# A change to a kernel

A Trainium2 kernel in raw Bass. Each change is traced through the code before it is run; then its result is given, and at the end why.

## The inputs

From the reference program:

~~~python
kernel_name = 'mk_early_fusion_d1_tok_img1024_r4_d589b7'
~~~

The reference program's inputs, by name, type and shape:

~~~text
x: float32 [32, 96, 96, 3]
txt: float32 [32, 128, 256]
L0_tok_W: float32 [256, 768]
L0_tok_b: float32 [256]
L0_attn_W_Q: float32 [256, 256]
L0_attn_W_K: float32 [256, 256]
L0_attn_W_V: float32 [256, 256]
L0_ffn_g_info: float32 [12, 2, 256]
L0_ffn_W_qkv: float32 [256, 768]
L0_ffn_W_proj: float32 [256, 256]
L0_ffn_b_proj: float32 [256]
~~~

## The kernel

This version passes the check below. Parts that the changes do not touch are left out, as marked.

~~~python
from contextlib import ExitStack
import concourse.bass as bass
from concourse import mybir
F32 = mybir.dt.float32
F16 = mybir.dt.float16
ALU = mybir.AluOpType
ACT = mybir.ActivationFunctionType
AX_X = mybir.AxisListType.X
B, D = 32, 256
NTOK, NTXT = 36, 128
T = NTOK + NTXT
PATCH = 768
H, DH, REG = 16, 16, 5
P = 128
TAIL = T - P
GAP = 64
PT = GAP + TAIL
NPAIR = B // 2
TQ = T + REG
QTAIL = TQ - P
KC = D // P
NE = B * NTOK // P
KE = PATCH // P
# ... lines 24 to 27 left out
KPAD = 192
# ... lines 29 to 32 left out
def need(eng, sem, count):
    if not isinstance(count, int) or count > 0:
        eng.wait_ge(sem, count)
def upto(count, most):
    return min(count, most) if isinstance(count, int) else count
def run_steps(eng, stages, first, loop_from, loop_to, last, unroll):
    def one(step, t, u):
        for lag, total, emit in stages:
            if t is None:
                n = step - lag
                if 0 <= n < total:
                    emit(n, n % unroll, n // unroll)
            else:
                emit(t * unroll + (u - lag), (u - lag) % unroll, t + (u - lag) // unroll)
    for step in range(first, loop_from):
        one(step, None, 0)
    with eng.Fori(loop_from // unroll, loop_to // unroll) as t:
        for u in range(unroll):
            one(None, t, u)
    for step in range(loop_to, last):
        one(step, None, 0)
def fusion_program(nc, xt, txt, w_tok, b_tok, a_wqt, a_wkt, a_wv, f_wqkv, f_wqt, f_g, f_wp, f_bp, consts, consts16, out):
# ... lines 55 to 61 left out
    with ExitStack() as whole:
# ... lines 63 to 69 left out
        wv2 = sb("wv2", [P, KC, D])
        wp = sb("wp", [P, KC, D])
        bp = sb("bp", [P, D])
        ident = con[:, C_ID:C_ID + P]
# ... lines 74 to 77 left out
def first_phase(nc, keep, scratch, xt, txt, w_tok, b_tok, a_wqt, a_wkt, a_wv, f_wqkv, f_wqt, f_g, f_wp, f_bp, consts):
    con, ident16, ident, h0, ht, x2t, wv2, wp, bp = keep
    with ExitStack() as ctx:
# ... lines 81 to 141 left out
        with nc.Block() as block:
            @block.sync
            def _(sp):
# ... lines 145 to 149 left out
                for dst, src in ((wqt, a_wqt), (wkt, a_wkt), (wv, a_wv)):
                    sp.dma_start(dst[:, :, :], src).then_inc(ld_w1, 16)
                sp.dma_start(wqk2[:, :, :], f_wqkv[:, :, 0:2 * D]).then_inc(ld_w2, 16)
                sp.dma_start(wv2[:, :, :], f_wqkv[:, :, 2 * D:3 * D]).then_inc(ld_w2, 16)
                sp.dma_start(wqt2[:, :, :], f_wqt).then_inc(ld_w2, 16)
                sp.dma_start(gcol[:, :], f_g).then_inc(ld_w2, 16)
                sp.dma_start(wp[:, :, :], f_wp).then_inc(ld_w2, 16)
# ... lines 157 to 176 left out
                def store_q(n, k, half):
                    sp.wait_ge(s["q_dup"], 2 * n + 2)
                    for i, src in enumerate((qh, ql)):
                        for c in range(KC):
                            dst = scratch["q"][c * 8:c * 8 + 8, i, :, :, :].rearrange("h d b t -> h d (b t)")
                            sp.dma_start(dst[:, :, bass.ds(n * 2 * TQ, 2 * TQ)],
                                         src[k][:, c, :, :].rearrange("p b t -> p (b t)")).then_inc(st_q[k], 16)
                def store_k(n, k, half):
                    sp.wait_ge(s["k_lo"], n + 1)
                    for i, src in enumerate((kh, kl)):
                        for c in range(KC):
                            dst = scratch["k"][c * 8:c * 8 + 8, i, :, :, :].rearrange("h d b t -> h d (b t)")
                            sp.dma_start(dst[:, :, bass.ds(n * 2 * T, 2 * T)], src[k][:, c, :]).then_inc(st_k[k], 16)
                def store_sim(n, k, half):
                    sp.wait_ge(s["sim_evac"], n + 1)
                    sp.sem_inc(s["sp_turn"], 1)
                    for i in range(2):
                        sp.dma_start(scratch["sim"][i, :, bass.ds(n * 2 * T, 2 * T)],
                                     ss[k][32 * (1 - i):32 * (1 - i) + H, :]).then_inc(st_s[k], 16)
                run_steps(sp, [(-1, NPAIR, load_h), (4, NPAIR, store_q), (4, NPAIR, store_k), (4, NPAIR, store_sim)],
                          -1, 6, 14, NS, 2)
                for j in range(2):
                    sp.wait_ge(st_q[j], 64 * NPAIR // 2)
                    sp.wait_ge(st_k[j], 64 * NPAIR // 2)
                    sp.wait_ge(st_s[j], 32 * NPAIR // 2)
            @block.gpsimd
            def _(pool):
# ... lines 204 to 211 left out
                def rstd(mv, ve, rs, i):
                    def emit(n, k, half):
                        pool.wait_ge(s[f"mv{i}_done"], (n + 1) * 3)
                        pool.sem_inc(s["pool_turn"], 1)
                        pool.tensor_scalar(ve[:, :], mv[:, :, 1], EPS, 1.0, ALU.add, ALU.mult).then_inc(s[f"ve{i}_done"], 1)
                        pool.wait_ge(s[f"ve{i}_done"], n + 1)
                        pool.tensor_tensor(rs[:, :], ve[:, :], mhalf[:, :], ALU.pow).then_inc(s[f"rs{i}_done"], 1)
                        pool.wait_ge(s[f"rs{i}_done"], n + 1)
                    return emit
                def register_copies(n, k, half):
                    pool.wait_ge(s["q_lo"], n + 1)
                    pool.sem_inc(s["pool_turn"], 1)
                    for i, t in enumerate((qh[k], ql[k])):
                        t3 = t[:, :, :, :].rearrange("p c b t -> p (c b) t")
                        pool.tensor_copy(t3[:, :, T:TQ], t3[:, :, 0:REG]).then_inc(s["q_dup"], 1)
                        pool.wait_ge(s["q_dup"], 2 * n + i + 1)
                        pool.sem_inc(s["pool_turn"], 1)
# ... lines 229 to 231 left out
            def _(pe):
                pe.wait_ge(ld_w0, 48)
                for n in range(NE):
# ... lines 235 to 237 left out
                    for c in range(KE):
                        mm = pe.matmul(pP[:, n % 2, 0:D], xi[n % 3][:, c, :], wt[:, c, :], start=(c == 0), stop=(c == KE - 1))
                    mm.then_inc(s["e_done"], 1)
                pe.wait_ge(ld_w1, 48)
                for i in range(KC):
                    for c in range(KC):
                        mm = pe.matmul(pV[:, 0, i * D:(i + 1) * D], wqt[:, c, i * P:(i + 1) * P], wkt[:, c, :],
                                       start=(c == 0), stop=(c == KC - 1))
                mm.then_inc(s["wqk_done"], 1)
# ... lines 247 to 249 left out
                for i in range(KC):
                    for c in range(KC):
                        mm = pe.matmul(pS[:, i * H:(i + 1) * H], wqt2[:, c, i * P:(i + 1) * P], gblk[:, c, :],
                                       start=(c == 0), stop=(c == KC - 1))
                mm.then_inc(s["wg_done"], 1)
# ... lines 255 to 257 left out
                def transpose_in(x, done):
                    for c in range(KC):
                        for j in range(3):
                            w = PT if j == 2 else P
                            mm = pe.transpose(pT[:, c, j * P:j * P + w], x[0:w, j, c * P:(c + 1) * P], ident[0:w, 0:w])
                    mm.then_inc(s[done], 1)
                def t1(n, k, half):
                    pe.wait_ge(s["x1_ready"], 3 * n + 3)
                    need(pe, s["x2t_ready"], (n - 2) * 2)
                    transpose_in(x1, "t1_done")
                def t2(n, k, half):
                    pe.wait_ge(s["x2_ready"], 3 * n + 3)
                    need(pe, s["x1t_ready"], upto((n + 3) * 2, 2 * NPAIR))
                    transpose_in(x2, "t2_done")
                def qproj(n, k, half):
                    pe.wait_ge(s["x1t_ready"], (n + 1) * 2)
                    need(pe, s["k_lo"], n - 2)
                    for m in range(KC):
                        for c in range(KC):
                            mm = pe.matmul(pP[:, m, 0:2 * T], wqk[:, c, m * P:(m + 1) * P],
                                           x1t[k][:, c, :, :].rearrange("p b t -> p (b t)"), start=(c == 0), stop=(c == KC - 1))
                    mm.then_inc(s["qt_done"], 1)
                def rows_by(lhs, rhs, done):
                    for b in range(2):
                        for c in range(KC):
                            pe.matmul(pV[:, 0, b * D:(b + 1) * D], lhs(b, c, 0, P), rhs(c), start=(c == 0), stop=(c == KC - 1))
                    for b in range(2):
                        w = GAP if b == 0 else TAIL
                        for c in range(KC):
                            mm = pe.matmul(pV[GAP * b:GAP * b + w, 1, 0:D], lhs(b, c, P, w), rhs(c), start=(c == 0), stop=(c == KC - 1))
                    mm.then_inc(s[done], 1)
                def vproj(n, k, half):
                    need(pe, s["h1_done"], (n - 1) * 3)
                    flat = x1t[k][:, :, :, :].rearrange("p c b t -> p c (b t)")
                    rows_by(lambda b, c, t, w: flat[:, c, b * T + t:b * T + t + w], lambda c: wv[:, c, :], "v_done")
                def scores(n, k, half):
                    pe.wait_ge(s["qt_ready"], n + 1)
                    need(pe, s["sm_done"], 3 * n)
                    flat = x1t[k][:, :, :, :].rearrange("p c b t -> p c (b t)")
                    for b in range(2):
# ... lines 298 to 300 left out
                    for b in range(2):
                        w = GAP if b == 0 else TAIL
                        for c in range(KC):
                            mm = pe.matmul(pS[GAP * b:GAP * b + w, 2 * P:2 * P + T], qt[:, c, b * T + P:b * T + P + w],
                                           flat[:, c, b * T:b * T + T], start=(c == 0), stop=(c == KC - 1))
                    mm.then_inc(s["s_done"], 1)
                def ptrans(n, k, half):
                    pe.wait_ge(s["p_ready"], 5 * n + 5)
                    need(pe, s["sim_evac"], n - 1)
                    for b in range(2):
                        pe.transpose(pR[:, b * P:(b + 1) * P], p0[:, b, :], ident)
                    pe.transpose(pR[:, 2 * P:2 * P + PT], p2[0:PT, 0:P], ident[0:PT, 0:PT])
                    pe.transpose(pR[0:PT, 2 * P + PT:2 * P + 2 * PT], p2[0:PT, P:P + PT], ident[0:PT, 0:PT]).then_inc(s["pt_done"], 1)
                def context(n, k, half):
                    pe.wait_ge(s["pts_ready"], (n + 1) * 2)
                    need(pe, s["v_ready"], upto((n + 2) * 2, 2 * NPAIR))
                    for b in range(2):
                        pe.matmul(pV[:, 0, b * D:(b + 1) * D], pts[:, b * P:(b + 1) * P], v0[k][:, b, :], start=True, stop=True)
                    for b in range(2):
                        w = GAP if b == 0 else TAIL
                        pe.matmul(pV[GAP * b:GAP * b + w, 1, 0:D], pts[:, 2 * P + GAP * b:2 * P + GAP * b + w], v0[k][:, b, :],
                                  start=True, stop=False, skip_group_check=True)
                    pe.matmul(pV[0:PT, 1, 0:D], ptt[0:PT, :], vt[k][0:PT, :], start=False, stop=True,
                              skip_group_check=True).then_inc(s["pv_done"], 1)
                def qk_columns(n, col, done):
                    for m in range(KC):
                        for c in range(KC):
                            mm = pe.matmul(pP[:, m, 0:2 * T], wqk2[:, c, col + m * P:col + (m + 1) * P],
                                           x2t[:, c, bass.ds(n * 2 * T, 2 * T)], start=(c == 0), stop=(c == KC - 1))
                    mm.then_inc(s[done], 1)
                def qcols(n, k, half):
                    pe.wait_ge(s["x2t_ready"], (n + 1) * 2)
                    need(pe, s["qt_ready"], upto(n + 3, NPAIR))
                    qk_columns(n, 0, "q_done")
                def kcols(n, k, half):
                    pe.wait_ge(s["q_lo"], n + 1)
                    qk_columns(n, D, "k_done")
                def simparts(n, k, half):
                    pe.wait_ge(s["q_hi"], 2 * n + 2)
                    need(pe, s["pts_ready"], upto((n + 2) * 2, 2 * NPAIR))
                    for c in range(KC):
                        pe.matmul(pR[32:64, 0:2 * T], con[:, C_OB + 32 * c:C_OB + 32 * c + 32], qsq[:, c, :],
                                  start=(c == 0), stop=(c == KC - 1), skip_group_check=True)
# ... lines 344 to 351 stand in the diff
                act.wait_ge(s["wqk_done"], 1)
                nc.scalar.activation(wqk[:, :, :].rearrange("p c d -> p (c d)"), pV[:, 0, :], ACT.Copy, scale=1.0 / 16.0).then_inc(s["wqk_ready"], 1)
                def exps(n, k, half):
                    act.wait_ge(s["nm_ready"], n + 1)
                    need(act, s["pt_done"], n)
# ... lines 357 to 359 left out
                    nc.scalar.activation(p2[0:PT, 0:P], sm[0:PT, 2 * P:3 * P], ACT.Exp, bias=nm[0:PT, 2:3],
                                         accum_out=su[0:PT, 2:3]).then_inc(s["p_ready"], 1)
                    for b in range(2):
                        r = slice(GAP * b, GAP * b + (GAP if b == 0 else TAIL))
                        nc.scalar.activation(p2[r, P + GAP * b:P + GAP * b + TAIL], sm[r, 3 * P:2 * P + T], ACT.Exp, bias=nm[r, 2:3],
                                             accum_out=su[r, 3:4]).then_inc(s["p_ready"], 1)
                def qt_copy(n, k, half):
                    act.wait_ge(s["qt_done"], n + 1)
                    need(act, s["s_done"], n)
                    nc.scalar.activation(qt[:, :, :], pP[:, :, 0:2 * T], ACT.Copy).then_inc(s["qt_ready"], 1)
                def v_copy(n, k, half):
                    act.wait_ge(s["v_done"], n + 1)
                    nc.scalar.activation(v0[k][:, :, :].rearrange("p b d -> p (b d)"), pV[:, 0, :], ACT.Copy).then_inc(s["v_ready"], 1)
                    nc.scalar.activation(vt[k][0:PT, :], pV[0:PT, 1, 0:D], ACT.Copy).then_inc(s["v_ready"], 1)
                def x1t_copy(n, k, half):
                    act.wait_ge(s["t1_done"], n + 1)
                    need(act, s["s_done"], n - 1)
                    nc.scalar.activation(x1t[k][:, :, :, 0:P], pT[:, :, 0:2 * P].rearrange("p c (b t) -> p c b t", b=2),
                                         ACT.Copy).then_inc(s["x1t_ready"], 1)
                    nc.scalar.activation(x1t[k][:, :, :, P:T],
                                         pT[:, :, 2 * P:3 * P].rearrange("p c (b t) -> p c b t", b=2)[:, :, :, 0:TAIL],
                                         ACT.Copy).then_inc(s["x1t_ready"], 1)
                def q_high(n, k, half):
                    act.wait_ge(s["q_done"], n + 1)
                    need(act, st_q[k], half * 64)
                    need(act, s["sim_done"], n)
                    q4 = pP[:, :, 0:2 * T].rearrange("p c (b t) -> p c b t", b=2)
                    nc.scalar.activation(qsq[:, :, :], pP[:, :, 0:2 * T], ACT.Square).then_inc(s["q_hi"], 1)
                    nc.scalar.activation(qh[k][:, :, :, 0:T], q4, ACT.Copy, scale=0.25).then_inc(s["q_hi"], 1)
                def k_high(n, k, half):
                    act.wait_ge(s["k_done"], n + 1)
                    need(act, st_k[k], half * 64)
                    nc.scalar.activation(kh[k][:, :, :], pP[:, :, 0:2 * T], ACT.Copy).then_inc(s["k_hi"], 1)
                def sim_copy(n, k, half):
# ... lines 394 to 400 stand in the diff
                dve.wait_ge(ld_w0, 48)
                dve.tensor_copy(ident16[:, :], ident).then_inc(s["id16_ready"], 1)
                for n in range(NE):
                    dve.wait_ge(s["e_done"], n + 1)
                    if n >= 3:
                        dve.wait_ge(st_he[n % 3], 16 * (n // 3))
                    dve.tensor_tensor(he[n % 3][:, :], pP[:, n % 2, 0:D], bt[:, :], ALU.add).then_inc(s["e_evac"], 1)
# ... lines 408 to 414 left out
                for c in range(KC):
                    dve.tensor_scalar(gblk[:, c, :], con[:, C_OB + 32 * c:C_OB + 32 * c + H], gn[:, c:c + 1], None,
# ... lines 417 to 419 left out
                dve.tensor_copy(wg[:, :, 0:H], pS[:, 0:KC * H].rearrange("p (c h) -> p c h", c=KC)).then_inc(s["wg_ready"], 1)
                def rows(n, j):
                    return h0[:, bass.ds(n * 2 + j, 1), :].rearrange("p a d -> p (a d)") if j < 2 else \
                        ht[0:PT, bass.ds(n, 1), :].rearrange("p a d -> p (a d)")
                def width(j):
                    return PT if j == 2 else P
                def stats(n, st, mv, i):
                    dve.sem_inc(s["dve_turn"], 1)
# ... lines 428 to 430 left out
                    dve.sem_inc(s["dve_turn"], 1)
# ... lines 432 to 438 left out
                def stats1(n, k, half):
                    dve.wait_ge(ld_h[k], half * 96 + 96)
                    stats(n, st1, mv1, 1)
                def norm1(n, k, half):
# ... lines 443 to 445 left out
                def masks(n, k, half):
                    dve.wait_ge(s["s_done"], n + 1)
                    need(dve, s["p_ready"], 5 * n)
                    dve.sem_inc(s["dve_turn"], 1)
                    for j, (c0, w, c) in enumerate(((0, P, C_M0), (P, P, C_M0), (2 * P, T, C_MT))):
                        r = width(j)
                        dve.tensor_tensor_reduce(sm[0:r, c0:c0 + w], pS[0:r, c0:c0 + w], con[0:r, c:c + w], 1.0, -3e38,
                                                 ALU.add, ALU.max, mx[0:r, j:j + 1]).then_inc(s["sm_done"], 1)
                    dve.wait_ge(s["sm_done"], 3 * n + 3)
                    dve.tensor_scalar(nm[:, :], mx[:, :], -1.0, None, ALU.mult).then_inc(s["nm_ready"], 1)
                def sums(n, k, half):
                    dve.wait_ge(s["p_ready"], 5 * n + 5)
                    dve.tensor_tensor(su[0:PT, 2:3], su[0:PT, 2:3], su[0:PT, 3:4], ALU.add).then_inc(s["sum_added"], 1)
                    dve.wait_ge(s["sum_added"], n + 1)
                    dve.reciprocal(rsum[:, :], su[:, 0:3]).then_inc(s["rsum_ready"], 1)
                def pts_copy(n, k, half):
                    dve.wait_ge(s["pt_done"], n + 1)
                    need(dve, s["pv_done"], n)
                    dve.tensor_copy(pts[:, :], pR[:, 0:2 * P + PT]).then_inc(s["pts_ready"], 1)
                    dve.tensor_copy(ptt[0:PT, :], pR[0:PT, 2 * P + PT:2 * P + 2 * PT]).then_inc(s["pts_ready"], 1)
                def h1_stats2(n, k, half):
                    dve.wait_ge(s["pv_done"], n + 1)
                    dve.wait_ge(s["rsum_ready"], n + 1)
                    for j in range(3):
                        r = width(j)
                        src = pV[:, 0, j * D:(j + 1) * D] if j < 2 else pV[0:PT, 1, 0:D]
                        dve.scalar_tensor_tensor(out=rows(n, j), in0=src, scalar=rsum[0:r, j:j + 1], in1=rows(n, j),
                                                 op0=ALU.mult, op1=ALU.add).then_inc(s["h1_done"], 1)
                    dve.wait_ge(s["h1_done"], 3 * n + 3)
                    stats(n, st2, mv2, 2)
                def norm2(n, k, half):
                    dve.wait_ge(s["rs2_done"], n + 1)
                    need(dve, s["t2_done"], n)
                    normalise(n, x2, mv2, rs2, "x2_ready")
                def x2t_copy(n, k, half):
# ... lines 481 to 483 left out
                    dve.tensor_copy(pair[:, :, :, P:T],
                                    pT[:, :, 2 * P:3 * P].rearrange("p c (b t) -> p c b t", b=2)[:, :, :, 0:TAIL]).then_inc(s["x2t_ready"], 1)
                def q_low(n, k, half):
                    dve.wait_ge(s["q_hi"], 2 * n + 2)
                    q4 = pP[:, :, 0:2 * T].rearrange("p c (b t) -> p c b t", b=2)
                    dve.scalar_tensor_tensor(out=ql[k][:, :, :, 0:T], in0=q4, scalar=0.25, in1=qh[k][:, :, :, 0:T],
                                             op0=ALU.mult, op1=ALU.subtract).then_inc(s["q_lo"], 1)
# ... lines 491 to 498 stand in the diff
    with ExitStack() as ctx:
        def sb(name, shape, dt=F32):
            return ctx.enter_context(nc.sbuf_tensor(name, shape, dt))
        def sem(name):
            return ctx.enter_context(nc.semaphore(name))
        sq = sb("sq", [P, H, QUARTER])
        num = sb("num", [P, H, QUARTER])
        nrm = sb("nrm", [P, H * QUARTER])
        rec = sb("rec", [P, H * QUARTER])
        cos = sb("cos", [P, H, QUARTER])
# ... lines 509 to 521 left out
        ps = ctx.enter_context(nc.psum_tensor("ps_class", [P, 512], F32))
# ... lines 523 to 525 left out
        with nc.Block() as block:
            @block.sync
            def _(sp):
                for i, dst in enumerate((sq, num)):
                    sp.dma_start(dst[:, :, :], scratch["sim"][i, :, :].rearrange("h (p t) -> p h t", t=QUARTER)).then_inc(ld, 16)
# ... lines 531 to 538 left out
            def _(pe):
                pe.wait_ge(dve_step, 8)
                pe.transpose(ps[0:2, 0:P], ext[:, :], ident).then_inc(ext_t, 1)
# ... lines 542 to 544 left out
            def _(dve):
# ... lines 546 to 572 left out
                dve.scalar_tensor_tensor(out=cn[:, :], in0=ca[:, :], scalar=-1.0, in1=nreg, op0=ALU.mult, op1=ALU.add).then_inc(dve_step, 1)
# ... lines 574 to 580 left out
def second_phase(nc, keep, scratch, consts16, out):
    con, ident16, ident, h0, ht, x2t, wv2, wp, bp = keep
    with ExitStack() as ctx:
# ... lines 584 to 589 left out
        QW = H * TQ + 32
        qs = [sb(f"qs{j}", [P, QW], F16) for j in range(4)]
        ks = [sb(f"ks{j}", [P, H, KPAD], F16) for j in range(4)]
# ... lines 593 to 596 left out
        em = sb("em", [P, H, TQ])
        et = sb("et", [P, H // 2, TQ])
        xc = [sb(f"xc{j}", [P, KC, 2 * T]) for j in range(2)]
        vm = [sb(f"vm{j}", [P, H, 32]) for j in range(4)]
        vt = [sb(f"vt2_{j}", [P, H, 32]) for j in range(4)]
        os_ = sb("os", [P, 4, TQ])
        rd = sb("rd", [P, 2, H])
        on = sb("on", [P, 2, D])
        OFW = KC * TQ + 24
        of = [sb(f"of{j}", [P, OFW]) for j in range(2)]
        hb = sb("hb", [P, 3, D])
        ot = [sb(f"ot{j}", [P, 3, D]) for j in range(2)]
        pA = [ps(f"pA{j}", [P, 512]) for j in range(2)]
        pB = [ps(f"pB{j}", [P, 512]) for j in range(2)]
        pO = ps("pO", [P, 2, 512])
        pX = ps("pX", [P, 2, 512])
        pM16 = pX[:, 1, :].bitcast(F16)
        names = ("set_up a_done a_max mh_ready mt_done mt_evac b_done e_ready pv_done os_ready c1_done rd_ready on_ready "
                 "c2_done of_copied of_ready v_done v_ready f_done hb_ready out_ready").split()
        s = {n: sem(n) for n in names}
        ld_set = sem("ld_set")
        ld_stack = [sem(f"ld_stack{j}") for j in range(4)]
        ld_shift = [sem(f"ld_shift{j}") for j in range(4)]
        ld_xc = [sem(f"ld_xc{j}") for j in range(2)]
        st_out = [sem(f"st_out{j}") for j in range(2)]
        def q_head(j, rows, h, c0, w):
            return qs[j][0:rows, h * TQ + c0:h * TQ + c0 + w]
# ... lines 624 to 628 left out
        def tiles(group):
# ... lines 630 to 632 left out
            return [(4 * g + 2 * i + j, GAP * j, i) for i in range(2) for j in range(2)]
        def pair_of(n, half, k):
            return half * 2 + k // 2
        with nc.Block() as block:
            @block.gpsimd
            def _(pool):
                blank = []
                for j in range(4):
                    blank += [(qs[j][64:P, :], 0.0), (qs[j][0:64, H * TQ:QW], 0.0), (ks[j][:, :, :], 0.0),
                              (vm[j][:, :, 16:32], 1.0), (vt[j][:, :, :], 0.0)]
                blank += [(of[j][:, KC * TQ:OFW], 0.0) for j in range(2)]
                for j in range(4):
                    v4 = vt[j][:, :, :].rearrange("p (g e) c -> p g e c", e=2)
                    blank += [(v4[GAP * e:GAP * e + TAIL, :, e, 16:17], 1.0) for e in range(2)]
# ... lines 647 to 649 left out
                def biased(n, k, half):
# ... lines 651 to 654 left out
                    pool.tensor_tensor(hb[:, 0:2, :], h0[:, bass.ds(p * 2, 2), :], bp[:, :].rearrange("p (a d) -> p a d", a=1).broadcast_to([P, 2, D]),
                                       ALU.add).then_inc(s["hb_ready"], 1)
                    pool.wait_ge(s["hb_ready"], 2 * p + 1)
                    pool.tensor_tensor(hb[0:PT, 2, :], ht[0:PT, bass.ds(p, 1), :].rearrange("p a d -> p (a d)"), bp[0:PT, :],
                                       ALU.add).then_inc(s["hb_ready"], 1)
                run_steps(pool, [(3, B, biased)], 2, *LOOP, NSTEP, 4)
            @block.sync
            def _(sp):
                sp.wait_ge(s["set_up"], SETUP + 8)
                for j in range(4):
                    q3 = qs[j][:, 0:H * TQ].rearrange("p (h t) -> p h t", h=H)
                    sp.dma_start(q3[65:66, :, T:TQ], consts16[0:1, 0:H * REG].rearrange("o (h t) -> o h t", h=H)).then_inc(ld_set, 16)
                    sp.dma_start(ks[j][SHIFT_ROW:P, :, 0:T], consts16[1:2, 0:H * T].rearrange("o (h t) -> o h t", h=H)).then_inc(ld_set, 16)
                def load_stack(n, k, half):
# ... lines 669 to 678 left out
                    for i, dst in enumerate((q3[64:66, :, 0:T], ks[k][64:66, :, 0:T])):
                        row = scratch["cls"][2 * i:2 * i + 2, bass.ds(n * T, T)].rearrange("r (a t) -> r a t", a=1)
                        sp.dma_start(dst, row.broadcast_to([2, H, T])).then_inc(ld_stack[k], 16)
                def load_xc(n, k, half):
# ... lines 683 to 686 left out
                    sp.dma_start(xc[k // 2][:, :, :], x2t[:, :, bass.ds(p * 2 * T, 2 * T)]).then_inc(ld_xc[k // 2], 16)
                def load_shift(n, k, half):
                    sp.wait_ge(s["mt_evac"], 2 * n + 2)
# ... lines 690 to 692 left out
                    for e in range(2):
                        sp.dma_start(q4[SHIFT_ROW:P, :, e, P:TQ], mrt[k % 2][:, GAP * e:GAP * e + QTAIL]).then_inc(ld_shift[k], 16)
                def store_out(n, k, half):
# ... lines 696 to 698 left out
                    pp = k // 2
                    sp.wait_ge(s["out_ready"], 3 * p + 3)
                    sp.dma_start(out[bass.ds(p * 2, 2), 0:P, :].rearrange("b t d -> t b d"), ot[pp][:, 0:2, :]).then_inc(st_out[pp], 16)
                    for b in range(2):
                        sp.dma_start(out[bass.ds(p * 2 + b, 1), P:T, :].rearrange("b t d -> t (b d)"),
                                     ot[pp][GAP * b:GAP * b + TAIL, 2, :]).then_inc(st_out[pp], 16)
                run_steps(sp, [(-1, B, load_stack), (0, B, load_xc), (1, B, load_shift), (3, B, store_out)], -1, 4, 28, NSTEP, 4)
                for j in range(2):
                    sp.wait_ge(st_out[j], 48 * NPAIR // 2)
            @block.tensor
            def _(pe):
                pe.wait_ge(ld_set, 128)
                pe.wait_ge(s["set_up"], SETUP + 8)
                def logits(pD, group, n, k, rows, shifted):
                    for h, at, slot in tiles(group):
                        if shifted:
                            lhs = ks[k][:, h, P:KPAD] if group[0] else ks[k][:, h, 0:P]
                            rhs = q_head(k, P, h, 0, TQ)
                        else:
                            lhs = q_head(k, rows, h, P, GAP) if group[0] else q_head(k, rows, h, 0, P)
                            rhs = ks[k][0:rows, h, 0:T]
                        w = TQ if shifted else T
                        m = GAP if group[0] else P
                        mm = pe.matmul(pD[at:at + m, slot * w:(slot + 1) * w], lhs, rhs, start=True, stop=True)
                    return mm
                def a_group(i):
                    def emit(n, k, half):
                        if i == 0:
                            pe.wait_ge(ld_stack[k], half * 112 + 112)
                        need(pe, s["a_max"], NG * n + i - 1)
                        logits(pA[i % 2], GROUPS[i], n, k, SHIFT_ROW, False).then_inc(s["a_done"], 1)
                    return emit
                def b_group(i):
                    def emit(n, k, half):
                        if i == 0:
                            pe.wait_ge(ld_shift[k], half * 48 + 48)
                        need(pe, s["e_ready"], NG * n + i - 1)
                        logits(pB[i % 2], GROUPS[i], n, k, P, True).then_inc(s["b_done"], 1)
                    return emit
# ... lines 738 to 746 stand in the diff
                            dst = pO[32 * q:32 * q + 32, a // 2, (a % 2) * TQ:(a % 2 + 1) * TQ]
                            pe.matmul(dst, vm[k][:, h, :], em[:, h, :], start=True, stop=False, skip_group_check=True)
                        for q in range(4):
                            h = 4 * a + q
                            dst = pO[32 * q:32 * q + 32, a // 2, (a % 2) * TQ:(a % 2 + 1) * TQ]
                            mm = pe.matmul(dst, vt[k][:, h, :], et[:, h // 2, :], start=False, stop=True, skip_group_check=True)
                        mm.then_inc(s["pv_done"], 1)
                    return emit
# ... lines 755 to 774 stand in the diff
                def c2(n, k, half):
                    pe.wait_ge(s["on_ready"], 2 * n + 2)
                    for c in range(KC):
# ... lines 778 to 807 stand in the diff
            def _(act):
                act.wait_ge(s["set_up"], SETUP + 8)
                def mt_copy(n, k, half):
                    act.wait_ge(s["mt_done"], n + 1)
                    if not isinstance(n, int) or n >= 2:
# ... lines 813 to 839 stand in the diff
                        act.wait_ge(s["b_done"], NG * n + i + 1)
                        need(act, s["pv_done"], 4 * (n - 1) + i // 3 + 1)
# ... lines 842 to 848 stand in the diff
                dve.wait_ge(s["set_up"], SETUP + 8)
                def a_max(i):
                    tail, g = GROUPS[i]
                    def emit(n, k, half):
                        dve.wait_ge(s["a_done"], NG * n + i + 1)
                        c0 = 16 + 2 * g if tail else 2 * g
                        dve.tensor_reduce(mx[k % 2][:, c0:c0 + 2], pA[i % 2][:, 0:2 * T].rearrange("p (a t) -> p a t", t=T),
                                          AX_X, ALU.max).then_inc(s["a_max"], 1)
                    return emit
                def negate(n, k, half):
# ... lines 859 to 893 stand in the diff
    r = np.arange(P)
    c[:, C_ID:C_ID + P] = np.eye(P)
    c[:, C_M0:C_M0 + P] = np.where(r[None, :] <= r[:, None], 0.0, MASKED)
    query = np.where(r < TAIL, P + r, np.where(r >= GAP, P + r - GAP, T))
    c[:, C_MT:C_MT + T] = np.where(np.arange(T)[None, :] <= query[:, None], 0.0, MASKED)
    c[:, C_BB:C_BB + P] = r[:, None] // DH == r[None, :] // DH
    for k in range(KC):
        c[:, C_OB + 32 * k:C_OB + 32 * k + H] = (k * P + r[:, None]) // DH == np.arange(H)[None, :]
# ... lines 902 to 906 left out
    c[:, C_HALF + 1] = np.where((r >= TAIL) & (r < QTAIL), 0.5, 1.0)
    c16 = np.zeros((2, H * T), np.float16)
    c16[0, 0:H * REG] = CLASS
# ... lines 910 to 944 left out
~~~

## The check

Each version is built for the chip and then run in the instruction-level simulator with its race detector on. The run must end, and the outputs must be finite and agree with the reference within bounds. A version can fail by a data race, a semaphore race, a deadlock, NaN or inf, wrong values, a read of memory that it has not written, or a refusal by the build. The simulator fills memory that was never written with NaN and refuses most reads of bytes that still belong to an earlier tile. The race detector takes semaphore waits and drains, with what follows from them, as order. Queue order serves between TensorE's matmuls and transposes, except in the row-tile case below; on another engine it does not order a compute instruction's write after an earlier compute instruction's read, whatever the distance. It also counts as data races, when nothing orders them, two engines on one PSUM bank and 32-partition quadrant, reads included; two matmuls from different row tiles of one tiling mode into one bank and quadrant; and two Pool instructions in which different Q7 cores both read or both write the same 16 partitions, the cores being counted from each operand's start partition. A wait on an engine's compute instruction covers its earlier compute instructions. Most reads of SBUF or PSUM bytes last written under another tensor's name are refused, padding included.

## Change 1, to the kernel above

~~~diff
--- before.py
+++ after.py
@@ -344,8 +344,8 @@
                         mm = pe.matmul(pR[0:32, 0:2 * T], wg[:, c, :], x2t[:, c, bass.ds(n * 2 * T, 2 * T)],
                                        start=(c == 0), stop=(c == KC - 1), skip_group_check=True)
                     mm.then_inc(s["sim_done"], 1)
-                run_steps(pe, [(2, NPAIR, qproj), (4, NPAIR, t2), (2, NPAIR, vproj), (1, NPAIR, t1), (4, NPAIR, qcols),
-                               (3, NPAIR, ptrans), (3, NPAIR, context), (4, NPAIR, kcols), (2, NPAIR, scores),
+                run_steps(pe, [(2, NPAIR, vproj), (4, NPAIR, t2), (2, NPAIR, qproj), (1, NPAIR, t1), (3, NPAIR, ptrans),
+                               (4, NPAIR, qcols), (2, NPAIR, scores), (3, NPAIR, context), (4, NPAIR, kcols),
                                (4, NPAIR, simparts)], 0, *LOOP, NS, 2)
             @block.scalar
             def _(act):
@@ -394,7 +394,7 @@
                     act.wait_ge(s["sim_done"], n + 1)
                     need(act, st_s[k], half * 32)
                     nc.scalar.activation(ss[k][:, :], pR[0:64, 0:2 * T], ACT.Copy).then_inc(s["sim_evac"], 1)
-                run_steps(act, [(3, NPAIR, exps), (2, NPAIR, qt_copy), (2, NPAIR, v_copy), (1, NPAIR, x1t_copy), (4, NPAIR, q_high),
+                run_steps(act, [(3, NPAIR, exps), (2, NPAIR, v_copy), (2, NPAIR, qt_copy), (1, NPAIR, x1t_copy), (4, NPAIR, q_high),
                                 (4, NPAIR, k_high), (4, NPAIR, sim_copy)], 0, *LOOP, NS, 2)
             @block.vector
             def _(dve):
@@ -491,8 +491,8 @@
                 def k_low(n, k, half):
                     dve.wait_ge(s["k_hi"], n + 1)
                     dve.tensor_tensor(kl[k][:, :, :], pP[:, :, 0:2 * T], kh[k][:, :, :], ALU.subtract).then_inc(s["k_lo"], 1)
-                run_steps(dve, [(3, NPAIR, masks), (4, NPAIR, x2t_copy), (1, NPAIR, norm1), (3, NPAIR, sums), (3, NPAIR, pts_copy),
-                                (4, NPAIR, q_low), (3, NPAIR, h1_stats2), (0, NPAIR, stats1), (4, NPAIR, k_low), (3, NPAIR, norm2)],
+                run_steps(dve, [(3, NPAIR, masks), (1, NPAIR, norm1), (4, NPAIR, x2t_copy), (3, NPAIR, sums), (3, NPAIR, pts_copy),
+                                (4, NPAIR, q_low), (0, NPAIR, stats1), (3, NPAIR, h1_stats2), (4, NPAIR, k_low), (3, NPAIR, norm2)],
                           0, 6, 16, NS, 2)
 def class_phase(nc, keep, scratch):
     con, ident16, ident = keep[:3]
@@ -738,9 +738,9 @@
                 def pv_group(a):
                     def emit(n, k, half):
                         if a == 0:
-                            p = pair_of(n, half, k)
-                            pe.wait_ge(s["v_ready"], 6 * p + 6)
-                            need(pe, s["os_ready"], n)
+                            pe.wait_ge(s["v_ready"], 6 * pair_of(n, half, k) + 6)
+                        if a % 2 == 0:
+                            need(pe, s["os_ready"], 2 * n - 1 + a // 2)
                         pe.wait_ge(s["e_ready"], NG * n + 3 * a + 3)
                         for q in range(4):
                             h = 4 * a + q
@@ -755,20 +755,23 @@
                 def max_rows(n, k, half):
                     pe.wait_ge(s["mh_ready"], n + 1)
                     if k % 2 == 0:
-                        need(pe, s["out_ready"], 3 * (pair_of(n, half, k) - 1))
+                        need(pe, s["out_ready"], 3 * (pair_of(n, half, k) - 2) + 1)
                     else:
-                        need(pe, s["v_ready"], 6 * (pair_of(n, half, k) + 1))
+                        pe.wait_ge(s["v_ready"], 6 * pair_of(n, half, k) + 4)
                     pe.transpose(pM16[0:16, 0:P], mh[k % 2][:, 0:16], ident16[:, :])
                     pe.transpose(pM16[0:8, P:2 * P], mh[k % 2][:, 16:24], ident16[:, :]).then_inc(s["mt_done"], 1)
-                def c1(n, k, half):
-                    pe.wait_ge(s["os_ready"], n + 1)
+                def c1_first(n, k, half):
+                    pe.wait_ge(s["os_ready"], 2 * n + 2)
+                    if k % 2 == 0:
+                        need(pe, s["out_ready"], 3 * pair_of(n, half, k))
+                    else:
+                        pe.wait_ge(s["v_ready"], upto(6 * (pair_of(n, half, k) + 2), 6 * NPAIR))
+                    need(pe, s["of_copied"], n)
+                    for a in range(4):
+                        mm = pe.transpose(pX[:, 0, a * P:(a + 1) * P], os_[:, a, 0:P], ident)
+                    mm.then_inc(s["c1_done"], 1)
+                def c1_tail(n, k, half):
                     need(pe, s["mt_evac"], upto(2 * n + 6, 2 * B))
-                    if isinstance(n, int) and n == B - 2:
-                        pe.wait_ge(s["out_ready"], 3 * (NPAIR - 1))
-                    if isinstance(n, int) and n == B - 1:
-                        pe.wait_ge(s["of_copied"], n)
-                    for a in range(4):
-                        pe.transpose(pX[:, 0, a * P:(a + 1) * P], os_[:, a, 0:P], ident)
                     for a in range(4):
                         mm = pe.transpose(pX[0:QTAIL, 1, a * P:(a + 1) * P], os_[:, a, P:TQ], ident)
                     mm.then_inc(s["c1_done"], 1)
@@ -778,30 +781,37 @@
                         pe.transpose(pX[:, 0, c * TQ:c * TQ + P], on[:, 0, c * P:(c + 1) * P], ident)
                         mm = pe.transpose(pX[:, 0, c * TQ + P:(c + 1) * TQ], on[0:QTAIL, 1, c * P:(c + 1) * P], ident[0:QTAIL, 0:QTAIL])
                     mm.then_inc(s["c2_done"], 1)
-                def rows_of(lhs, w_, done):
-                    for b in range(2):
+                def rows_of(part, lhs, w_, done):
+                    for b in range(2) if part == 0 else (part - 1,):
+                        w, t, at = (GAP if b == 0 else TAIL, P, GAP * b) if part == 0 else (P, 0, 0)
+                        dst = pX[at:at + w, 1, 0:D] if part == 0 else pX[:, 0, b * D:(b + 1) * D]
                         for c in range(KC):
-                            pe.matmul(pX[:, 0, b * D:(b + 1) * D], lhs(b, c, 0, P), w_[:, c, :], start=(c == 0), stop=(c == KC - 1))
-                    for b in range(2):
-                        w = GAP if b == 0 else TAIL
-                        for c in range(KC):
-                            mm = pe.matmul(pX[GAP * b:GAP * b + w, 1, 0:D], lhs(b, c, P, w), w_[:, c, :], start=(c == 0), stop=(c == KC - 1))
+                            mm = pe.matmul(dst, lhs(b, c, t, w), w_[:, c, :], start=(c == 0), stop=(c == KC - 1))
                     mm.then_inc(s[done], 1)
-                def vproj(n, k, half):
-                    if k % 2 == 1:
-                        return
-                    p, pp = pair_of(n, half, k), k // 2
-                    pe.wait_ge(ld_xc[pp], half * 16 + 16)
-                    pe.wait_ge(s["mt_evac"], 2 * n + 2)
-                    need(pe, s["of_copied"], n - 1)
-                    rows_of(lambda b, c, t, w: xc[pp][:, c, b * T + t:b * T + t + w], wv2, "v_done")
-                def project(n, k, half):
-                    if k % 2 == 0:
-                        return
-                    pe.wait_ge(s["of_ready"], n + 1)
-                    rows_of(lambda b, c, t, w: of[b][:, c * TQ + t:c * TQ + t + w], wp, "f_done")
-                between = {1: [(3, B, pv_group(3)), (1, B, max_rows)], 3: [(3, B, c1)], 4: [(2, B, pv_group(0))], 6: [(3, B, c2)],
-                           7: [(2, B, pv_group(1))], 9: [(1, B, vproj), (3, B, project)], 10: [(2, B, pv_group(2))]}
+                def vproj(part):
+                    def emit(n, k, half):
+                        if k % 2 == 1:
+                            return
+                        pp = k // 2
+                        if part == 0:
+                            pe.wait_ge(ld_xc[pp], half * 16 + 16)
+                            pe.wait_ge(s["mt_evac"], 2 * n + 2)
+                        if part == 1:
+                            need(pe, s["of_copied"], n - 1)
+                        rows_of(part, lambda b, c, t, w: xc[pp][:, c, b * T + t:b * T + t + w], wv2, "v_done")
+                    return emit
+                def project(part):
+                    def emit(n, k, half):
+                        if k % 2 == 0:
+                            return
+                        if part == 0:
+                            pe.wait_ge(s["of_ready"], n + 1)
+                        rows_of(part, lambda b, c, t, w: of[b][:, c * TQ + t:c * TQ + t + w], wp, "f_done")
+                    return emit
+                between = {0: [(3, B, pv_group(3))], 1: [(1, B, max_rows)], 2: [(3, B, c1_first)], 3: [(3, B, c1_tail)],
+                           4: [(2, B, pv_group(0))], 6: [(3, B, c2)], 7: [(2, B, pv_group(1))],
+                           8: [(1, B, vproj(0)), (3, B, project(0))], 9: [(1, B, vproj(1)), (3, B, project(1))],
+                           10: [(2, B, pv_group(2))], 11: [(1, B, vproj(2)), (3, B, project(2))]}
                 run_steps(pe, [stage for i in range(NG) for stage in [(2, B, b_group(i)), (0, B, a_group(i))] + between.get(i, [])],
                           0, *LOOP, NSTEP, 4)
             @block.scalar
@@ -813,27 +823,33 @@
                         act.wait_ge(ld_shift[(k - 2) % 4], 48 * (half + 1 if k >= 2 else half))
                     nc.scalar.activation(mr[k % 2][:, :], pM16[0:16, 0:P], ACT.Copy).then_inc(s["mt_evac"], 1)
                     nc.scalar.activation(mrt[k % 2][:, :], pM16[0:8, P:2 * P], ACT.Copy).then_inc(s["mt_evac"], 1)
-                def os_copy(n, k, half):
-                    act.wait_ge(s["pv_done"], 4 * n + 4)
-                    need(act, s["c1_done"], n)
-                    nc.scalar.activation(os_[:, :, :].rearrange("p (i a) t -> p i (a t)", i=2), pO[:, :, 0:2 * TQ], ACT.Copy).then_inc(s["os_ready"], 1)
+                def os_copy(i):
+                    def emit(n, k, half):
+                        act.wait_ge(s["pv_done"], 4 * n + 2 * i + 2)
+                        need(act, s["c1_done"], 2 * n)
+                        nc.scalar.activation(os_[:, 2 * i:2 * i + 2, :].rearrange("p a t -> p (a t)"), pO[:, i, 0:2 * TQ],
+                                             ACT.Copy).then_inc(s["os_ready"], 1)
+                    return emit
                 def of_copy(n, k, half):
                     act.wait_ge(s["c2_done"], n + 1)
                     nc.scalar.activation(of[k % 2][:, 0:KC * TQ], pX[:, 0, 0:KC * TQ], ACT.Copy).then_inc(s["of_copied"], 1)
-                def v_copy(n, k, half):
+                def v_tails(n, k, half):
                     if k % 2 == 1:
                         return
-                    p = pair_of(n, half, k)
-                    act.wait_ge(s["v_done"], p + 1)
+                    act.wait_ge(s["v_done"], 3 * pair_of(n, half, k) + 1)
                     need(act, s["pv_done"], 4 * (n - 2))
-                    for b in range(2):
-                        nc.scalar.activation(vm[k + b][:, :, 0:16], pX[:, 0, b * D:(b + 1) * D].rearrange("p (h d) -> p h d", h=H),
-                                             ACT.Copy).then_inc(s["v_ready"], 1)
                     for b in range(2):
                         src = pX[GAP * b:GAP * b + TAIL, 1, 0:D].rearrange("p (g e d) -> p g e d", e=2, d=DH)
                         dst = vt[k + b][:, :, 0:16].rearrange("p (g e) d -> p g e d", e=2)
                         for e in range(2):
                             nc.scalar.activation(dst[GAP * e:GAP * e + TAIL, :, e, :], src[:, :, e, :], ACT.Copy).then_inc(s["v_ready"], 1)
+                def v_first(n, k, half):
+                    if k % 2 == 1:
+                        return
+                    act.wait_ge(s["v_done"], 3 * pair_of(n, half, k) + 3)
+                    for b in range(2):
+                        nc.scalar.activation(vm[k + b][:, :, 0:16], pX[:, 0, b * D:(b + 1) * D].rearrange("p (h d) -> p h d", h=H),
+                                             ACT.Copy).then_inc(s["v_ready"], 1)
                 def e_group(i):
                     tail, g = GROUPS[i]
                     def emit(n, k, half):
@@ -842,7 +858,8 @@
                         dst = (et if tail else em)[:, 2 * g:2 * g + 2, :].rearrange("p a t -> p (a t)")
                         nc.scalar.activation(dst, pB[i % 2][:, 0:2 * TQ], ACT.Exp).then_inc(s["e_ready"], 1)
                     return emit
-                between = {0: [(1, B, mt_copy)], 1: [(3, B, os_copy)], 6: [(3, B, of_copy)], 9: [(1, B, v_copy)]}
+                between = {0: [(3, B, os_copy(1))], 1: [(1, B, mt_copy)], 6: [(3, B, of_copy)], 7: [(2, B, os_copy(0))], 8: [(1, B, v_tails)],
+                           11: [(1, B, v_first)]}
                 run_steps(act, [stage for i in range(NG) for stage in [(2, B, e_group(i))] + between.get(i, [])], 0, *LOOP, NSTEP, 4)
             @block.vector
             def _(dve):
@@ -859,35 +876,44 @@
                     dve.wait_ge(s["a_max"], NG * n + NG)
                     need(dve, s["mt_done"], n - 1)
                     dve.tensor_scalar(mh[k % 2][:, :], mx[k % 2][:, :], -1.0, -CLASS, ALU.mult, ALU.max).then_inc(s["mh_ready"], 1)
-                def norm(n, k, half):
-                    dve.wait_ge(s["c1_done"], n + 1)
-                    need(dve, s["c2_done"], n)
-                    for i, r in ((0, P), (1, QTAIL)):
+                def denominators(i):
+                    def emit(n, k, half):
+                        r = QTAIL if i else P
+                        dve.wait_ge(s["c1_done"], 2 * n + 1 + i)
                         t4 = pX[0:r, i, :].rearrange("p (h e) -> p h e", e=32)
                         dve.reciprocal(rd[0:r, i, :].rearrange("p (h a) -> p h a", a=1), t4[:, :, 16:17]).then_inc(s["rd_ready"], 1)
-                    dve.wait_ge(s["rd_ready"], 2 * n + 2)
-                    for i, r in ((0, P), (1, QTAIL)):
+                    return emit
+                def norm(i):
+                    def emit(n, k, half):
+                        r = QTAIL if i else P
+                        dve.wait_ge(s["rd_ready"], 2 * n + 1 + i)
+                        need(dve, s["c2_done"], n)
                         t4 = pX[0:r, i, :].rearrange("p (h e) -> p h e", e=32)
                         dve.scalar_tensor_tensor(out=on[0:r, i, :].rearrange("p (h d) -> p h d", h=H), in0=t4[:, :, 0:16],
                                                  scalar=con[0:r, C_HALF + i:C_HALF + i + 1],
                                                  in1=rd[0:r, i, :].rearrange("p (h a) -> p h a", a=1).broadcast_to([r, H, DH]),
                                                  op0=ALU.mult, op1=ALU.mult).then_inc(s["on_ready"], 1)
+                    return emit
                 def registers(n, k, half):
                     dve.wait_ge(s["of_copied"], n + 1)
                     o3 = of[k % 2][:, 0:KC * TQ].rearrange("p (c t) -> p c t", c=KC)
                     dve.tensor_tensor(o3[:, :, 0:REG], o3[:, :, 0:REG], o3[:, :, T:TQ], ALU.add).then_inc(s["of_ready"], 1)
-                def residual(n, k, half):
-                    if k % 2 == 0:
-                        return
-                    p, pp = pair_of(n, half, k), k // 2
-                    dve.wait_ge(s["f_done"], p + 1)
-                    dve.wait_ge(s["hb_ready"], 2 * p + 2)
-                    need(dve, st_out[pp], 48 * half)
-                    for j in range(3):
-                        r = PT if j == 2 else P
-                        src = pX[:, 0, j * D:(j + 1) * D] if j < 2 else pX[0:PT, 1, 0:D]
-                        dve.tensor_tensor(ot[pp][0:r, j, :], src, hb[0:r, j, :], ALU.add).then_inc(s["out_ready"], 1)
-                between = {3: [(3, B, norm)], 7: [(3, B, registers)], 10: [(3, B, residual)], 11: [(0, B, negate)]}
+                def residual(tails):
+                    def emit(n, k, half):
+                        if k % 2 == 0:
+                            return
+                        p, pp = pair_of(n, half, k), k // 2
+                        dve.wait_ge(s["f_done"], 3 * p + (1 if tails else 3))
+                        dve.wait_ge(s["hb_ready"], 2 * p + 2)
+                        need(dve, st_out[pp], 48 * half)
+                        if tails:
+                            dve.tensor_tensor(ot[pp][0:PT, 2, :], pX[0:PT, 1, 0:D], hb[0:PT, 2, :], ALU.add).then_inc(s["out_ready"], 1)
+                        else:
+                            for j in range(2):
+                                dve.tensor_tensor(ot[pp][:, j, :], pX[:, 0, j * D:(j + 1) * D], hb[:, j, :], ALU.add).then_inc(s["out_ready"], 1)
+                    return emit
+                between = {3: [(3, B, denominators(0))], 4: [(3, B, norm(0)), (3, B, denominators(1))], 5: [(3, B, norm(1))],
+                           7: [(3, B, registers)], 9: [(3, B, residual(True))], 11: [(0, B, negate), (3, B, residual(False))]}
                 run_steps(dve, [stage for i in range(NG) for stage in [(0, B, a_max(i))] + between.get(i, [])], 0, *LOOP, NSTEP, 4)
 def _constants(np):
     c = np.zeros((P, C_END), np.float32)
~~~

### Trace

1. The hunks in order.
 - PE list, first phase: `vproj` and `qproj` swap, so `vproj` leads. `ptrans` moves before `qcols`, and `scores` before `context` and `kcols`. Touches pV, pP, pS, pR and x1t.
 - ACT list: `v_copy` now precedes `qt_copy` (v0, vt, qt).
 - DVE list: `norm1` precedes `x2t_copy`, and `stats1` precedes `h1_stats2`.
 - `pv_group`: the `os_ready` wait is split per pO bank.
 - `max_rows`, `c1_first`, `c1_tail`: pX banks 0 and 1 get separate waits. `c1_done` now counts two per head set.
 - `rows_of`, `vproj(part)`, `project(part)`: three parts, tails (bank 1) first. `v_done` and `f_done` count three per pair.
 - ACT: `os_copy(i)`, `v_tails`, `v_first`, on `os_ready` and `v_ready`.
 - DVE: `denominators(i)`, `norm(i)`, `residual(tails)`, on `rd_ready`, `on_ready` and `out_ready`.

2. PE list, first trips. `one` emits stages in list order with `n = step - lag` when `0 <= n < total`. Step 0 emits nothing, since the smallest lag is 1. Step 1 emits only `t1(0)`. Step 2 emits `vproj(0)`, then `qproj(0)`, `t1(1)` and `scores(0)`; `t2` would have n = -2 and is skipped. So `vproj(0)` is the PE work immediately after `t1(0)`.

3. What does `vproj(0)` read, and behind which wait? It reads `flat = x1t[k]...` with k = 0, as the stationary operand of `rows_by`: `lhs(b, c, 0, P)`, then `lhs(b, c, P, w)`. Its only wait is `need(pe, s["h1_done"], (n - 1) * 3)`, with count -3; `need` emits nothing for it. The body is printed in full and the diff does not alter it. `rows_by` has no wait either.

4. Who writes x1t[0]? `x1t_copy(0)` on ACT, at ACT step 1, behind `act.wait_ge(s["t1_done"], n + 1)`, that is 1. `t1_done` is raised by the last transpose of `t1(0)`. The write can therefore begin only after `t1(0)`, and the first PE wait on it is `pe.wait_ge(s["x1t_ready"], (n + 1) * 2)` in `qproj(0)`. Before the change `qproj(0)` stood ahead of `vproj(0)` and lent it that wait; now it comes after.

5. Could a left-out line carry the order? Lines 255 to 257 come before the step loop, hence before `t1(0)` is issued. A wait there for a result of `t1(0)` would stall for ever, so they cannot order this copy. Between `t1(0)` and `vproj(0)` the printed list emits nothing on PE. The Trainium skill's overview says engines are independent and synchronise only through semaphores, so nothing orders ACT's write of x1t[0] against PE's read.

6. Middle trips: does a later `vproj` have cover?
 - At step s, `vproj(s-2)` needs `x1t_copy(s-2)`, run at ACT step s-1. In PE step s-1, `kcols(s-5)` waits `q_lo` for s-4.
 - That comes from DVE `q_low(s-5)`, which waited on `q_hi` of ACT `q_high(s-5)`. In ACT step s-1, `q_high` stands after `x1t_copy(s-2)`. A wait on an engine's compute instruction covers its earlier compute instructions, so s >= 5 is ordered until the drain.
 - For s = 3, `vproj(1)` has count 0. The step 2 waits reach `qt_ready` 1, and `qt_copy(0)` stands before `x1t_copy(1)` on ACT. It is exposed as well.
 - For s = 4, `v_ready` 4 from `context(0)` ends at `v_copy(1)`, again before `x1t_copy(2)`. `h1_done` 3 leads to the same older work. It is exposed too.
 - The last trip, `vproj(15)` at step 17, follows step 16, where `kcols(11)` still runs. It is covered.

7. Other first-phase moves. `context(n)` overwrites pV after `need(... v_ready, upto((n + 2) * 2, ...))`, which covers `v_copy(n+1)`; that closes. `scores(n)` before `context` keeps its own waits on `qt_ready` and `sm_done`; `masks(n-1)` runs in the same DVE step ahead of anything new it would need from `context`. No cycle appears in the printed waits. The bodies of `normalise` and `stats` are left out.

8. pO split. `pv_group(0)` of n waits `os_ready` 2n-1, which is `os_copy(0)` of n-1; `pv_group(2)` waits 2n, its bank 1 copy. `os_copy(i)` waits `pv_done` 4n+2 or 4n+4. For n = 1: 1, 2, 6 and 8. These match the issue order on ACT.

9. pX bank 1. For odd n = 2p+1, `max_rows` waits `v_ready` 6p+4, exactly the four `v_tails` copies of pair p. For even n = 2p it waits `out_ready` 3(p-2)+1, the tail residual of pair p-2, issued first. `c1_tail` waits `mt_evac` 2n+6, the evacuation of n+2. These close.

10. pX bank 0. `c1_first` waits `out_ready` 3p or `v_ready` 6(p+2), plus `of_copied` n. For n = 1 (p = 0), 12 means pairs 0 and 1, both projected by step 3, while `c1_first(1)` runs at step 4. `denominators(i)` waits 2n+1+i on `c1_done`; `norm(i)` waits the same count on `rd_ready`. `project(1)` follows `of_ready`. These close.

11. Weighing. The second-phase counts hold where traced. The reorder leaves `vproj(0)` reading x1t[0] with no wait while `x1t_copy(0)` writes it, on every schedule, with two more exposed trips behind it. PE would probably read before the copy lands, so the bytes may also be unwritten or NaN, but the root is an unordered read and write of the same SBUF bytes. The forecast is a data race on x1t in the first phase.

Verdict before the run: it fails with a data race (chance of passing: 4 in 100).

### Result

The version failed with a data race.

~~~text
RaceCondition: Single-core race (core 0)
WRITE(x1t0) without proper synchronization with prior op READ(x1t0) which is PE instruction #70, but this WRITE is only synchronized with PE instructions through #69.
Prior Instruction I-865 :  PE Matmult out=[dt.float32@pV_set:[[1024, 128], [1, 256]]] in=[dt.float32@wv_set:[[512, 128], [1, 256]], dt.float32@x1t0_set:[[656, 128], [1, 128]]] start_tensor_calc=True stop_tensor_calc=False tile_size=(128, 128) tile_position=(0, 0) 
Current Instruction I-1501 : ACT Activation wait:S[t1_done]>=1 out=[dt.float32@x1t0_set:[[656, 128], [164, 4], [1, 128]]] in=[dt.float32@pT_set:[[1024, 128], [512, 2], [1, 256]], 0, 1, 0] func=ActivationFunctionType.Copy  update:S[x1t_ready]++1
~~~

## Trying a fix

Step 4 found it. PE instruction #70, I-865, is the first matmul of `vproj(0)`, reading x1t0; ACT's I-1501 is `x1t_copy(0)`, whose `t1_done` wait reaches only #69. `vproj` needs its own `x1t_ready` wait, which keeps the new order and covers step 6's trips.

~~~diff
--- before.py
+++ after.py
@@ -288,4 +288,5 @@
                     mm.then_inc(s[done], 1)
                 def vproj(n, k, half):
+                    pe.wait_ge(s["x1t_ready"], (n + 1) * 2)
                     need(pe, s["h1_done"], (n - 1) * 3)
                     flat = x1t[k][:, :, :, :].rearrange("p c b t -> p c (b t)")
~~~

Two copies per pair make `(n + 1) * 2` exact, and they also follow ACT's copy of pV into `wqk`. `x1t_copy(n)` runs one step before `vproj(n)` and waits for no later PE work, so no cycle arises. The risk lies in the second phase, which the first fault hid: `v_done` now counts three per pair, and the left-out lines of `load_xc` may use it. The printed counts there close, so a pass is likely. Chance of passing: 83 in 100.

The patched version passed the check.

The run confirms the cause and the patch, though only in the simulator, not on a chip. The wait cures the fault and adds no excess order: `vproj(n)` needs those copies, and the new list order stays. It leaves the equal wait in `qproj` redundant but harmless. The forecast's risk over `load_xc` rested on left-out lines and did not show. The other hunks passed together; none was tested alone.

## Why change 1 failed

The deciding rule is a skill page's: engines run in parallel and synchronise only through semaphores. Queue order on PE says nothing about ACT's copy.

A chip would be harmed too (not run): PE can read x1t[0] before the copy has landed.

The trace in hindsight. The verdict before the run was right, and by the true cause: steps 2 to 4 decided it.

One number is false. Step 6 says "step 16, where `kcols(11)` still runs". With lag 4, step 16 runs `kcols(12)`, as the step's own s-5 gives for s = 17; the cover it claims still holds.

The two further exposed trips in step 6, `vproj(1)` and `vproj(2)`, recount correctly, but the message reports only the pair of `vproj(0)` and `x1t_copy(0)`, so the failing run does not show them. The patched version has neither, since the wait stands in `vproj` for every n.

Step 7 left `normalise` and `stats` open because their bodies are left out. The patched version's pass shows no fault there in the simulator.

To carry over. When stages on one engine's list are reordered, check for each stage moved forward whether a wait for the bytes that it reads or overwrites stood in a stage that used to run before it and now runs after it, and trace the first trips, where `need` with a count of zero or less emits nothing.
